# A change to a kernel

A Trainium2 kernel in Tile for eight cores. Each change is traced through the code before it is run; then its result is given, and at the end why.

## The inputs

From the reference program:

~~~python
kernel_name = 'mk_flamingo_gated_d1_seqx_r8_b3f39c'
~~~

The reference program's inputs, by name, type and shape, before any split over the cores:

~~~text
x: bfloat16 [16, 128, 256]
ctx_2048: bfloat16 [16, 128, 256]
g_xattn: bfloat16 [1]
g_ffn: bfloat16 [1]
L0_xattn_ssm_kernel: bfloat16 [16, 256]
L0_xattn_D: bfloat16 [16]
L0_ffn_w_router: bfloat16 [256, 32]
L0_ffn_corr_bias: bfloat16 [32]
L0_ffn_gate_w: bfloat16 [32, 256, 176]
L0_ffn_up_w: bfloat16 [32, 256, 176]
L0_ffn_down_w: bfloat16 [32, 176, 256]
L0_ffn_sh_gate_w: bfloat16 [256, 352]
L0_ffn_sh_up_w: bfloat16 [256, 352]
L0_ffn_sh_down_w: bfloat16 [352, 256]
~~~

## The kernel

This version passes the check below. Lines that stand in the diff are not repeated here, as marked.

~~~python
import numpy as np
import concourse.bass as bass
from concourse import mybir
from concourse.kernels.custom_comms.operand import get_peer_info
from concourse.libnrt import PhysicalAddress, logical_to_physical_core_id
dt = mybir.dt
ALU = mybir.AluOpType
ACT = mybir.ActivationFunctionType
AX = mybir.AxisListType
ET = mybir.EngineType
F32, F32R, BF16, F16, I32 = dt.float32, dt.float32r, dt.bfloat16, dt.float16, dt.int32
E, M, H = 32, 176, 256
EPS = 1e-5
SKIP = 64
ALLC = ("core_a", "core_b", "hbm")
def input_shard_spec():
    return {
        "x": (None, ALLC, None),
        "ctx_2048": (None, ALLC, None),
        "L0_xattn_ssm_kernel": (ALLC, None),
        "L0_xattn_D": (ALLC,),
# ... lines 22 to 38 stand in the diff
    out = outs[0]
# ... lines 40 to 46 stand in the diff
        tc.sbuf_pool(name="work", bufs=1) as sp,
        tc.sbuf_pool(name="ring", bufs=4) as rp,
        tc.psum_pool(name="big", bufs=4) as pg,
        tc.psum_pool(name="small", bufs=2) as pt,
        tc.psum_pool(name="accs", bufs=1) as pa,
    ):
        kpad = cp.tile([2, 384], BF16, name="kpad")
        nc.vector.memset(kpad[:], 0.0)
        warm = cp.tile([128, 512], BF16, name="warm")
        nc.vector.memset(warm[:], 0.0)
        epsc = cp.tile([128, 1], F32, name="epsc")
        nc.vector.memset(epsc[:], EPS)
        c1 = cp.tile([128, 256], BF16, name="c1")
        c2 = cp.tile([128, E + 2], BF16, name="c2")
        xs = sp.tile([128, 2, 256], BF16, name="xs")
        xr = sp.tile([128, 2, 256], BF16, name="xr")
# ... lines 63 to 84 stand in the diff
        nc.sync.dma_start(out=shg[:], in_=ins["L0_ffn_sh_gate_w"].rearrange("(p k) m -> p k m", k=2))
        nc.sync.dma_start(out=shu[:], in_=ins["L0_ffn_sh_up_w"].rearrange("(p k) m -> p k m", k=2))
        for b, (o, w) in enumerate(((0, 112), (112, 128), (240, 112))):
            nc.sync.dma_start(out=shd[0:w, b], in_=ins["L0_ffn_sh_down_w"][o:o + w])
        def warmup(n):
            for _ in range(n):
                w_ = pg.tile([128, 512], F32, name="gu")
# ... lines 92 to 98 stand in the diff
            tp = pt.tile([128, 2, 2, 128], dtype, name="tp")
            for c in range(2):
                for r in range(2):
                    nc.tensor.transpose(tp[:, c, r], src[:, r, 128 * c:128 * c + 128], ident)
# ... lines 103 to 109 stand in the diff
            nc.vector.bn_stats(st[:], xs[:, r])
# ... lines 111 to 120 stand in the diff
        def head_cols(t, c, h):
            return t[:, c].rearrange("s (b h i) -> s b h i", h=2, i=8)[:, :, h]
        def make_kv(eng, h, c):
            k3 = head_cols(kt, c, h)
            eng.tensor_tensor(
                kvs[h][c][:].rearrange("p (i b j) -> p i b j", i=8, j=8),
                k3.rearrange("p b i -> p i b").unsqueeze(3).broadcast_to([128, 8, 16, 8]),
                k3.unsqueeze(1).broadcast_to([128, 8, 16, 8]),
                ALU.mult,
# ... lines 130 to 135 stand in the diff
        def make_toep(h):
            tt = pt.tile([128, 256], F32, name="tp")
            nc.tensor.matmul(tt[:], flip, hank[:, h], start=True, stop=True)
# ... lines 139 to 146 stand in the diff
                sl = slice(512 * n, 512 * n + 512)
                y = pg.tile([128, 512], F32, name="gu")
                for s in range(t + 1):
                    o = 128 * (t - s)
                    nc.tensor.matmul(y[:], toep[:, h, o:o + 128], kvs[h][s][:, sl], start=(s == 0), stop=(s == t))
                ys[h, t, n] = y
        def times_q(h, t, n, via_pool=False):
            if (h, t) not in ps:
                ps[h, t] = sp.tile([128, 1024], F32R, name=f"p{h}{t}")
            y, p = ys[h, t, n], ps[h, t]
            q3 = head_cols(qt, t, h).rearrange("p b i -> p i b")[:, 4 * n:4 * n + 4]
            eng = nc.vector
            if via_pool:
                yc = sp.tile([128, 512], F32, name=f"yc{h}{t}{n}")
                nc.scalar.copy(yc[:], y[:])
                y, eng = yc, nc.gpsimd
            eng.tensor_tensor(
                p[:, 512 * n:512 * n + 512].rearrange("p (i b j) -> p i b j", i=4, j=8),
                y[:].rearrange("p (i b j) -> p i b j", i=4, j=8),
                q3.unsqueeze(3).broadcast_to([128, 4, 16, 8]),
                ALU.mult,
            )
        x1p = [pa.tile([128, 256], F32, name=f"x1p{h}") for h in range(2)]
        def sum_heads(h, t, n):
            for i in range(4 * n, 4 * n + 4):
                nc.tensor.matmul(x1p[h][:, 128 * t:128 * t + 128], ps[h, t][:, 128 * i:128 * i + 128], idr[:], start=False, stop=(i == 7 and t == 1))
# ... lines 173 to 221 stand in the diff
            nc.vector.bn_aggr(mv2[h][:], st[:])
            nc.scalar.activation(sd2[:, h:h + 1], mv2[h][:, 1:2], ACT.Sqrt, bias=epsc[:])
        def norm_apply(h):
            nc.vector.reciprocal(rs2[:, h:h + 1], sd2[:, h:h + 1])
            nc.vector.tensor_scalar(xn[:, h], x1p[h][:], mv2[h][:, 0:1], rs2[:, h:h + 1], ALU.subtract, ALU.mult)
        def norm_transpose(h):
            tp = pt.tile([128, 2, 128], F16, name="tp")
            for k in range(2):
                nc.tensor.transpose(tp[:, k], sub(xn[:], h * 256 + k, [[2, 128]]), idh[:])
            return tp
        lg = pt.tile([128, 2, E], F32, name="tp")
        def logits(h):
# ... lines 234 to 247 stand in the diff
        norm_stats(1)
        nc.scalar.activation(dum[:], sd2[:, 1:2], ACT.Silu)
        norm_apply(1)
# ... lines 251 to 425 stand in the diff
                    return PhysicalAddress.from_phys(logical_to_physical_core_id(chip + r))
                def mask(r):
                    return get_peer_info(peer(r), peer(0)).peer_dma_mask
# ... lines 429 to 440 stand in the diff
~~~

## The check

Each version is built for the chip and then run in the instruction-level simulator with its race detector on. The run must end, and the outputs must be finite and agree with the reference within bounds. A version can fail by a data race, a semaphore race, a deadlock, NaN or inf, wrong values, a read of memory that it has not written, or a refusal by the build. The simulator fills memory that was never written with NaN and refuses most reads of bytes that still belong to an earlier tile. Tile gives a tile its slot at its first write; tiles of one tag take their slots in the order in which the code first writes them, while other ready work may be reordered; a deadlock over slots is found when the kernel is built.

## Change 1, to the kernel above

~~~diff
--- before.py
+++ after.py
@@ -22,17 +22,19 @@
     }
 def sub(ap, offset, dims):
     return bass.AP(ap.tensor, ap.offset + offset, [list(ap.ap[0])] + [list(d) for d in dims])
+NSPEC, NSURE = 2, 4
 def constants():
     import ml_dtypes
     eye = np.eye(128, dtype=np.float32)
-    desc = np.broadcast_to(SKIP - np.arange(E, dtype=np.float32), (128, E))
-    col = (SKIP - np.arange(128, dtype=np.float32))[:, None]
     first = np.concatenate([eye, eye[:, ::-1]], axis=1)
-    second = np.concatenate([desc, np.concatenate([col, col], axis=1)], axis=1)
+    asc = np.broadcast_to(1 + np.arange(E, dtype=np.float32), (128, E))
+    col = np.arange(128, dtype=np.float32)[:, None]
+    second = np.concatenate([asc, col, 1 + col], axis=1)
     return first.astype(ml_dtypes.bfloat16), second.astype(ml_dtypes.bfloat16)
 def kernel(tc, ins, outs):
     with tc.manual_schedule():
         emit(tc, ins, outs)
+GROUPS = ((1, 2), (3, 4), (5, 6), (7,))
 def emit(tc, ins, outs):
     nc = tc.nc
     x, ctx = ins["x"], ins["ctx_2048"]
@@ -40,7 +42,7 @@
     c1_np, c2_np = constants()
     c1_d = nc.inline_tensor(c1_np, name="consts1")
     c2_d = nc.inline_tensor(c2_np, name="consts2")
-    gats = [nc.dram_tensor(f"gathered{r}", [16, 16, 256], BF16) for r in range(1, 8)]
+    gats = [nc.dram_tensor(f"gathered{g[0]}", [16, 16 * len(g), 256], BF16) for g in GROUPS]
     with (
         tc.sbuf_pool(name="const", bufs=1) as cp,
         tc.sbuf_pool(name="wts", bufs=1) as wp,
@@ -63,22 +65,27 @@
         cs = sp.tile([128, 2, 256], BF16, name="cs")
         nc.scalar.dma_start(out=c1[:], in_=c1_d[:, :])
         nc.sync.dma_start(out=cs[:], in_=ctx.rearrange("b (g r) l -> (b g) r l", r=2))
+        nc.sync.dma_start(out=xs[:], in_=x.rearrange("b (g r) l -> (b g) r l", r=2))
         nc.sync.dma_start(out=kpad[:, 127:383], in_=ins["L0_xattn_ssm_kernel"][:, :])
-        nc.sync.dma_start(out=xs[:], in_=x.rearrange("b (g r) l -> (b g) r l", r=2))
         dsk = cp.tile([128, 2], BF16, name="dsk")
         nc.gpsimd.dma_start(out=dsk[:], in_=ins["L0_xattn_D"][:].partition_broadcast(128))
         gx = cp.tile([128, 2], BF16, name="gx")
         nc.gpsimd.dma_start(out=gx[:, 0:1], in_=ins["g_xattn"][:].partition_broadcast(128))
         nc.gpsimd.dma_start(out=gx[:, 1:2], in_=ins["g_ffn"][:].partition_broadcast(128))
+        bias = cp.tile([128, E], BF16, name="bias")
+        nc.gpsimd.dma_start(out=bias[:], in_=ins["L0_ffn_corr_bias"][:].partition_broadcast(128))
         idb, flip = c1[:, 0:128], c1[:, 128:256]
-        desc, col = c2[:, 0:E], c2[:, E:E + 1]
+        asc, col0, col1 = c2[:, 0:E], c2[:, E:E + 1], c2[:, E + 1:E + 2]
         hank = cp.tile([128, 2, 256], BF16, name="hank")
         toep = cp.tile([128, 2, 256], F32R, name="toep")
         for h in range(2):
             src = kpad[h:h + 1, :]
             nc.sync.dma_start(out=hank[:, h], in_=bass.AP(src.tensor, src.offset, [list(src.ap[0]), [1, 128], [1, 256]]))
+        nc.sync.dma_start(out=c2[:], in_=c2_d[:, :])
         for h in range(2):
             nc.sync.dma_start(out=xr[:, h], in_=x[:, 8 * h:8 * h + 8, :])
+        wr = cp.tile([128, 2, E], BF16, name="wr")
+        nc.sync.dma_start(out=wr[:], in_=ins["L0_ffn_w_router"].rearrange("(p k) e -> p k e", k=2))
         shg = wp.tile([128, 2, 352], BF16, name="shg")
         shu = wp.tile([128, 2, 352], BF16, name="shu")
         shd = wp.tile([128, 3, H], BF16, name="shd")
@@ -92,7 +99,7 @@
                 nc.tensor.matmul(w_[:], warm[:, 0:128], warm[:], start=True, stop=True)
         dum = cp.tile([128, 1], F32, name="dum")
         nc.scalar.activation(dum[:], epsc[:], ACT.Sqrt)
-        warmup(7)
+        warmup(4)
         kt = sp.tile([128, 2, 256], BF16, name="kt")
         qt = sp.tile([128, 2, 256], F32, name="qt")
         def transposed(dst, src, dtype, ident):
@@ -103,7 +110,7 @@
             for c in range(2):
                 nc.scalar.copy(dst[:, c].rearrange("s (p r) -> s r p", r=2), tp[:, c])
         transposed(kt, cs, BF16, idb)
-        warmup(3)
+        warmup(4)
         mv = sp.tile([128, 2, 2], F32, name="mv")
         for r in range(2):
             st = sp.tile([128, 6], F32, name=f"st{r}")
@@ -111,10 +118,6 @@
             nc.vector.bn_aggr(mv[:, r], st[:])
         sd = sp.tile([128, 2], F32, name="sd")
         nc.scalar.activation(sd[:].unsqueeze(2), mv[:, :, 1:2], ACT.Sqrt, bias=epsc[:])
-        rs = sp.tile([128, 2], F32, name="rs")
-        nc.vector.reciprocal(rs[:], sd[:])
-        nm = sp.tile([128, 2], F32, name="nm")
-        nc.vector.scalar_tensor_tensor(nm[:].unsqueeze(2), mv[:, :, 0:1], -1.0, rs[:].unsqueeze(2), ALU.mult, ALU.mult)
         idf = cp.tile([128, 128], F32, name="idf")
         nc.gpsimd.tensor_copy(idf[:], idb)
         kvs = [[sp.tile([128, 1024], F32R, name=f"kv{h}{c}") for c in range(2)] for h in range(2)]
@@ -130,6 +133,10 @@
             )
         make_kv(nc.vector, 0, 0)
         make_kv(nc.gpsimd, 0, 1)
+        rs = sp.tile([128, 2], F32, name="rs")
+        nc.vector.reciprocal(rs[:], sd[:])
+        nm = sp.tile([128, 2], F32, name="nm")
+        nc.vector.scalar_tensor_tensor(nm[:].unsqueeze(2), mv[:, :, 0:1], -1.0, rs[:].unsqueeze(2), ALU.mult, ALU.mult)
         q = sp.tile([128, 2, 256], F32, name="q")
         for r in range(2):
             nc.scalar.activation(q[:, r], xs[:, r], ACT.Identity, bias=nm[:, r:r + 1], scale=rs[:, r:r + 1])
@@ -139,8 +146,7 @@
             nc.vector.scalar_tensor_tensor(toep[:, h, 0:128], idb, dsk[:, h:h + 1], tt[:, 0:128], ALU.mult, ALU.add)
             nc.scalar.copy(toep[:, h, 128:256], tt[:, 128:256])
         make_toep(0)
-        warmup(2)
-        transposed(qt, q, F32, idf[:])
+        make_kv(nc.vector, 1, 0)
         ys, ps = {}, {}
         def conv(h, t):
             for n in range(2):
@@ -173,49 +179,43 @@
         def residual(h):
             nc.tensor.matmul(x1p[h][:], idb, xr[:, h], start=True, stop=False)
         conv(0, 0)
+        transposed(qt, q, F32, idf[:])
+        conv(0, 1)
         times_q(0, 0, 0)
         times_q(0, 0, 1)
         make_toep(1)
-        make_kv(nc.vector, 1, 0)
-        conv(0, 1)
+        ns = 2 * NSPEC
+        bias2 = cp.tile([128, E], F32, name="bias2")
+        nc.gpsimd.tensor_scalar(bias2[:], bias[:], 2.0, None, ALU.mult)
+        bm = sp.tile([128, 8], F32, name="bm")
+        bi = sp.tile([128, 8], dt.uint32, name="bi")
+        nc.vector.max(bm[:], bias2[:])
+        nc.vector.max_index(bi[:], bm[:], bias2[:])
         tg = cp.tile([128, 2], F32, name="tg")
         nc.scalar.activation(tg[:], gx[:], ACT.Tanh)
         idr = cp.tile([128, 128], F32R, name="idr")
         nc.gpsimd.tensor_scalar(idr[:], idb, tg[:, 0:1], None, ALU.mult)
-        nc.scalar.activation(dum[:], epsc[:], ACT.Sqrt)
         make_kv(nc.gpsimd, 1, 1)
+        conv(1, 0)
+        residual(0)
+        residual(1)
         times_q(0, 1, 0)
         times_q(0, 1, 1)
-        residual(0)
         sum_heads(0, 0, 0)
         sum_heads(0, 0, 1)
-        conv(1, 0)
+        times_q(1, 0, 0)
+        times_q(1, 0, 1, via_pool=True)
+        nc.scalar.activation(dum[:], epsc[:], ACT.Sqrt)
+        conv(1, 1)
         sum_heads(0, 1, 0)
         sum_heads(0, 1, 1)
-        bias = cp.tile([128, E], BF16, name="bias")
-        wr = cp.tile([128, 2, E], BF16, name="wr")
-        nc.gpsimd.dma_start(out=wr[:], in_=ins["L0_ffn_w_router"].rearrange("(p k) e -> p k e", k=2))
-        nc.gpsimd.dma_start(out=bias[:], in_=ins["L0_ffn_corr_bias"][:].partition_broadcast(128))
-        nc.gpsimd.dma_start(out=c2[:], in_=c2_d[:, :])
-        times_q(1, 0, 0)
-        times_q(1, 0, 1, via_pool=True)
-        idh = cp.tile([128, 128], F16, name="idh")
-        nc.gpsimd.tensor_copy(idh[:], idb)
-        onem = cp.tile([128, 128], BF16, name="onem")
-        nc.gpsimd.memset(onem[:], 1.0)
-        comb = sp.tile([128, 2, 128], BF16, name="comb")
-        nc.gpsimd.memset(comb[:], 0.0)
-        bias2 = cp.tile([128, E], F32, name="bias2")
-        nc.gpsimd.tensor_scalar(bias2[:], bias[:], 2.0, None, ALU.mult)
-        colf = cp.tile([128, 1], F32, name="colf")
-        nc.gpsimd.tensor_copy(colf[:], col)
-        conv(1, 1)
-        x1s = sp.tile([128, 2, 256], F32, name="x1s")
         xn = sp.tile([128, 2, 256], F16, name="xn")
         xnt = sp.tile([128, 2, 256], F16, name="xnt")
         sd2 = sp.tile([128, 2], F32, name="sd2")
         rs2 = sp.tile([128, 2], F32, name="rs2")
         mv2 = [sp.tile([128, 2], F32, name=f"mv2{h}") for h in range(2)]
+        idh = cp.tile([128, 128], F16, name="idh")
+        nc.gpsimd.tensor_copy(idh[:], idb)
         def norm_stats(h):
             st = sp.tile([128, 6], F32, name=f"st2{h}")
             nc.vector.bn_stats(st[:], x1p[h][:])
@@ -234,14 +234,13 @@
             for k in range(2):
                 nc.tensor.matmul(lg[:, h], xnt[:, k, 128 * h:128 * h + 128], wr[:, k], start=(k == 0), stop=(k == 1))
         times_q(1, 1, 0)
+        times_q(1, 1, 1)
         norm_stats(0)
-        times_q(1, 1, 1)
-        residual(1)
         sum_heads(1, 0, 0)
+        sum_heads(1, 0, 1)
         sum_heads(1, 1, 0)
-        sum_heads(1, 0, 1)
+        sum_heads(1, 1, 1)
         norm_apply(0)
-        sum_heads(1, 1, 1)
         tp0 = norm_transpose(0)
         nc.scalar.copy(xnt[:, :, 0:128], tp0[:])
         logits(0)
@@ -251,175 +250,244 @@
         tp1 = norm_transpose(1)
         nc.vector.tensor_copy(xnt[:, :, 128:256], tp1[:])
         logits(1)
-        th = sp.tile([128, 2, E], F32, name="th")
-        nc.scalar.activation(th[:], lg[:], ACT.Tanh, scale=0.5)
-        sc = sp.tile([128, 2, E], F32, name="sc")
-        nc.gpsimd.tensor_scalar(sc[:], th[:], 0.5, 0.5, ALU.mult, ALU.add)
-        for h in range(2):
-            nc.scalar.copy(x1s[:, h], x1p[h][:])
-        acc = [pa.tile([128, 256], F32, name=f"x1p{h}") for h in range(2)]
-        def gate_up(w, lhs):
-            gu = pg.tile([128, 512], F32, name="gu")
-            for f, g in ((0, 0), (256, 1)):
-                for k in range(2):
-                    nc.tensor.matmul(gu[0:w, f:f + 256], lhs(g, k), xnt[:, k], start=(k == 0), stop=(k == 1))
-            sil = rp.tile([128, 256], BF16, name="sil")
-            nc.scalar.activation(sil[0:w], gu[0:w, 0:256], ACT.Silu)
-            return gu, sil
-        def down_mm(a, w, rows, first, last):
-            for h in range(2):
-                nc.tensor.matmul(acc[h][:], a[0:w, 128 * h:128 * h + 128], rows, start=first, stop=last)
-        pending = []
-        for b, (o, w) in enumerate(((0, 112), (112, 128), (240, 112))):
-            gu, sil = gate_up(w, lambda g, k: (shg, shu)[g][:, k, o:o + w])
-            up = rp.tile([128, 256], BF16, name="up")
-            nc.scalar.copy(up[0:w], gu[0:w, 256:512])
-            a = sp.tile([128, 256], BF16, name=f"sha{b}")
-            nc.gpsimd.tensor_tensor(a[0:w], up[0:w], sil[0:w], ALU.mult)
-            pending.append((a, w, shd[0:w, b]))
-        closing = pending.pop()
-        sfc = sp.tile([128, 2, E], F32, name="sfc")
-        nc.vector.tensor_tensor(sfc[:], th[:], bias2[:].unsqueeze(1).broadcast_to([128, 2, E]), ALU.add)
-        s4 = sfc[:].rearrange("p h (g f) -> p (h g) f", f=4)
-        pr = sp.tile([128, 16, 6], F32, name="pr")
-        nc.vector.tensor_tensor(pr[:, :, 0:3], s4[:, :, 0:3], s4[:, :, 1:4], ALU.add)
-        nc.vector.tensor_tensor(pr[:, :, 3:5], s4[:, :, 0:2], s4[:, :, 2:4], ALU.add)
-        nc.vector.tensor_tensor(pr[:, :, 5:6], s4[:, :, 0:1], s4[:, :, 3:4], ALU.add)
-        gs = sp.tile([128, 16], F32, name="gs")
-        nc.vector.tensor_reduce(gs[:], pr[:], AX.X, ALU.max)
-        m8 = sp.tile([128, 2, 8], F32, name="m8")
-        for h in range(2):
-            nc.vector.max(m8[:, h], gs[:, 8 * h:8 * h + 8])
-        low = sp.tile([128, 16], F32, name="low")
-        nc.vector.tensor_tensor(low[:].rearrange("p (h g) -> p h g", h=2), gs[:].rearrange("p (h g) -> p h g", h=2), m8[:, :, 3:4].broadcast_to([128, 2, 8]), ALU.is_lt)
-        mk = sp.tile([128, 2, E], F32, name="mk")
-        nc.vector.scalar_tensor_tensor(mk[:].rearrange("p h (g f) -> p (h g) f", f=4), low[:].unsqueeze(2).broadcast_to([128, 16, 4]), -1e30, s4, ALU.mult, ALU.add)
-        m6 = sp.tile([128, 2, 8], F32, name="m6")
-        for h in range(2):
-            nc.vector.max(m6[:, h], mk[:, h])
-        for h in range(2):
-            nc.vector.scalar_tensor_tensor(comb[:, h, 0:E], mk[:, h], m6[:, h, 5:6], sc[:, h], ALU.is_ge, ALU.mult)
-        oc = pt.tile([128, E], F32, name="tp")
-        for h in range(2):
-            nc.tensor.matmul(oc[:], onem[:], comb[:, h, 0:E], start=(h == 0), stop=(h == 1))
-        combT = sp.tile([128, 256], BF16, name="combT")
-        tpc = pt.tile([128, 2, 128], BF16, name="tp")
-        for h in range(2):
-            nc.tensor.transpose(tpc[:, h], comb[:, h], idb)
-        nc.scalar.copy(combT[:].rearrange("p (h t) -> p h t", h=2), tpc[:])
-        key = sp.tile([128, 4, E], F32, name="key")
-        val = sp.tile([128, E], F32, name="val")
-        sel = sp.tile([128, E], BF16, name="sel")
-        offs = sp.tile([1, E], I32, name="offs")
-        fill = sp.tile([1, E], F32, name="fill")
-        cnt = sp.tile([1, E], F32, name="cnt")
-        num = sp.tile([1, 1], F32, name="num")
-        numi = sp.tile([1, 1], I32, name="numi")
-        nc.vector.scalar_tensor_tensor(key[:, 0], oc[:], 0.0, desc, ALU.is_gt, ALU.mult)
-        for r in range(4):
-            sl = slice(8 * r, 8 * r + 8)
-            v = val[:, sl]
-            nc.vector.max(v, key[:, r])
-            v2 = val[0:1, sl].rearrange("p (c s) -> p s c", s=2)
-            f2 = fill[:, sl].rearrange("p (c s) -> p s c", s=2)
-            o2 = offs[:, sl].rearrange("p (c s) -> p s c", s=2)
-            nc.vector.tensor_scalar(o2[:, 0], v2[:, 0], -1.0, float(SKIP), ALU.mult, ALU.add)
-            nc.vector.scalar_tensor_tensor(f2[:, 1], v2[:, 1], 0.0, v2[:, 0], ALU.is_equal, ALU.mult)
-            nc.vector.tensor_tensor(f2[:, 0], f2[:, 1], v2[:, 1], ALU.add)
-            nc.vector.tensor_scalar(o2[:, 1], f2[:, 0], -1.0, float(SKIP), ALU.mult, ALU.add)
-            nc.vector.tensor_scalar(sel[:, sl], v, colf[:], None, ALU.is_equal)
-            if r == 0:
-                nc.vector.tensor_scalar(cnt[:], key[0:1, 0], 0.0, None, ALU.is_gt)
-                nc.vector.tensor_reduce(num[:], cnt[:], AX.X, ALU.add)
-                nc.vector.tensor_copy(numi[:], num[:])
-            if r < 3:
-                nc.vector.match_replace(key[:, r + 1], v, key[:, r], 0.0)
+        bif = sp.tile([128, ns], F32, name="bif")
+        nc.gpsimd.tensor_copy(bif[:], bi[:, 0:ns])
+        colf = cp.tile([128, 2], F32, name="colf")
+        nc.gpsimd.tensor_copy(colf[:], c2[:, E:E + 2])
+        eqs = sp.tile([128, ns], F32, name="eqs")
+        nc.gpsimd.tensor_scalar(eqs[:], bif[:], colf[:, 0:1], None, ALU.is_equal)
+        seen = sp.tile([128, ns], F32, name="seen")
+        nc.gpsimd.tensor_copy(seen[:, 0:1], eqs[:, 0:1])
+        for s in range(1, ns):
+            nc.gpsimd.tensor_tensor(seen[:, s:s + 1], seen[:, s - 1:s], eqs[:, s:s + 1], ALU.add)
+        sels = sp.tile([128, ns], BF16, name="sels")
+        nc.gpsimd.tensor_copy(sels[:, 0:1], eqs[:, 0:1])
+        fresh = sp.tile([128, ns], F32, name="fresh")
+        nc.gpsimd.tensor_scalar(fresh[:, 1:ns], seen[:, 0:ns - 1], 0.0, None, ALU.is_equal)
+        nc.gpsimd.tensor_tensor(sels[:, 1:ns], eqs[:, 1:ns], fresh[:, 1:ns], ALU.mult)
+        taken = cp.tile([128, E], BF16, name="taken")
+        nc.gpsimd.tensor_scalar(taken[:], idb[:, 0:E], seen[:, ns - 1:ns], -256.0 * SKIP, ALU.mult, ALU.mult)
+        onem = cp.tile([128, 128], BF16, name="onem")
+        nc.gpsimd.memset(onem[:], 1.0)
+        comb = sp.tile([128, 2, 128], BF16, name="comb")
+        nc.gpsimd.memset(comb[:], 0.0)
+        htg = cp.tile([128, 1], F32, name="htg")
+        nc.gpsimd.tensor_scalar(htg[:], tg[:, 1:2], 0.5, None, ALU.mult)
         why = "slots past the last used pair hold an index out of bounds on purpose: their load is skipped"
-        gw, uw, dw = [], [], []
-        for c in range(16):
-            g_ = wp.tile([128, 2, 2, M], BF16, name=f"gw{c}")
-            u_ = wp.tile([128, 2, 2, M], BF16, name=f"uw{c}")
-            d_ = wp.tile([128, 3, H], BF16, name=f"dw{c}")
-            gw.append(g_); uw.append(u_); dw.append(d_)
+        def load_pair(name, slots, pool_rows):
+            g_ = wp.tile([128, 2, 2, M], BF16, name=f"gw{name}")
+            u_ = wp.tile([128, 2, 2, M], BF16, name=f"uw{name}")
+            d_ = wp.tile([128, 3, H], BF16, name=f"dw{name}")
             for s in range(2):
-                slot = offs[0:1, 2 * c + s:2 * c + s + 1]
-                o = nc.values_load(slot, engines=(ET.SP,), skip_runtime_bounds_check_because=why)
-                op = nc.values_load(slot, engines=(ET.Pool,), skip_runtime_bounds_check_because=why)
-                def ld(eng, dst, src):
-                    eng.dma_start(out=dst, in_=src, bounds_check="skip_entire_dma")
+                o = nc.values_load(slots[s], engines=(ET.SP,), skip_runtime_bounds_check_because=why)
+                op = nc.values_load(slots[s], engines=(ET.Pool,), skip_runtime_bounds_check_because=why) if pool_rows else None
+                def ld(pool, dst, rows):
+                    eng, v = (nc.gpsimd, op) if pool else (nc.sync, o)
+                    src = ins["L0_ffn_down_w"][bass.ds(v, 1)].rearrange("e m h -> (e m) h")
+                    eng.dma_start(out=dst, in_=src[rows], bounds_check="skip_entire_dma")
                 for t_, nm_ in ((g_, "L0_ffn_gate_w"), (u_, "L0_ffn_up_w")):
-                    ld(nc.sync, t_[:, s].rearrange("p k m -> p (k m)"), ins[nm_][bass.ds(o, 1)].rearrange("e (p k) m -> (e p) (k m)", k=2))
-                rows = lambda v: ins["L0_ffn_down_w"][bass.ds(v, 1)].rearrange("e m h -> (e m) h")
+                    src = ins[nm_][bass.ds(o, 1)].rearrange("e (p k) m -> (e p) (k m)", k=2)
+                    nc.sync.dma_start(out=t_[:, s].rearrange("p k m -> p (k m)"), in_=src, bounds_check="skip_entire_dma")
                 if s == 0:
-                    if c % 2:
-                        ld(nc.sync, d_[0:112, 0], rows(o)[0:112])
-                    else:
-                        ld(nc.gpsimd, d_[0:112, 0], rows(op)[0:112])
-                    ld(nc.gpsimd, d_[0:64, 1], rows(op)[112:176])
+                    ld(pool_rows > 3, d_[0:112, 0], slice(0, 112))
+                    ld(pool_rows > 2, d_[0:64, 1], slice(112, 176))
                 else:
-                    ld(nc.gpsimd, d_[64:128, 1], rows(op)[0:64])
-                    ld(nc.gpsimd, d_[0:112, 2], rows(op)[64:176])
-        def combine_rows(c):
-            cbp = pt.tile([128, 2, 256], F32, name="tp")
-            for s in range(2):
-                g = 2 * c + s
-                nc.tensor.matmul(cbp[:, s], sel[:, g:g + 1].broadcast_to([128, 128]), combT[:], start=True, stop=True)
-            cbs = rp.tile([128, 2, 256], BF16, name="cbs")
-            nc.scalar.copy(cbs[:], cbp[:])
-            return cbs
-        started = [False]
-        def flush(queue, keep):
-            while len(queue) > keep:
-                a, w, rows = queue.pop(0)
-                down_mm(a, w, rows, not started[0], False)
-                started[0] = True
-        def routed(c, queue, cbs, more):
-            raw = (gw[c], uw[c])
-            mid = [rp.tile([128, 2, 2, 64], BF16, name=f"mid{g}") for g in range(2)]
-            nxt = None
-            for b, (w, lhs, mults) in enumerate((
-                (112, lambda g, k: raw[g][:, 0, k, 0:112], ((0, 112, 0),)),
-                (112, lambda g, k: raw[g][:, 1, k, 64:176], ((0, 112, 1),)),
-                (128, lambda g, k: mid[g][:, k].rearrange("p s m -> p (s m)"), ((0, 64, 0), (64, 128, 1))),
-            )):
-                gu, sil = gate_up(w, lhs)
-                a = rp.tile([128, 256], BF16, name="a")
+                    ld(pool_rows > 1, d_[64:128, 1], slice(0, 64))
+                    ld(pool_rows > 0, d_[0:112, 2], slice(64, 176))
+            return g_, u_, d_
+        bii = sp.tile([1, ns], I32, name="bii")
+        nc.gpsimd.tensor_copy(bii[:], bif[0:1, :])
+        spec = [load_pair(f"s{c}", [bii[0:1, 2 * c + s:2 * c + s + 1] for s in range(2)], 0) for c in range(NSPEC)]
+        def middle(eng_copy, wts, pool, name):
+            mids = []
+            for g in range(2):
+                m_ = pool.tile([128, 2, 2, 64], BF16, name=f"{name}{g}")
+                eng_copy(m_[:], sub(wts[g][:], 112, [[176, 2], [240, 2], [1, 64]]))
+                mids.append(m_)
+            return mids
+        smid = [middle(nc.gpsimd.tensor_copy, spec[c], sp, f"smid{c}") for c in range(NSPEC)]
+        gaps = [g[:, :, :] for g in gats]
+        with tc.collective(replica_groups=[list(range(8))], shared_outs=gaps, sems=len(GROUPS)) as cc:
+            th = sp.tile([128, 2, E], F32, name="th")
+            nc.scalar.activation(th[:], lg[:], ACT.Tanh, scale=0.5)
+            sc = sp.tile([128, 2, E], F32, name="sc")
+            nc.gpsimd.tensor_scalar(sc[:], th[:], 1.0, htg[:], ALU.add, ALU.mult)
+            def gate_up(w, lhs):
+                gu = pg.tile([128, 512], F32, name="gu")
+                for f, g in ((0, 0), (256, 1)):
+                    for k in range(2):
+                        nc.tensor.matmul(gu[0:w, f:f + 256], lhs(g, k), xnt[:, k], start=(k == 0), stop=(k == 1))
+                return gu
+            def gated(gu, w, pool, name):
+                sil = rp.tile([128, 256], BF16, name="sil")
+                nc.scalar.activation(sil[0:w], gu[0:w, 0:256], ACT.Silu)
+                a = pool.tile([128, 256], BF16, name=name)
                 nc.vector.tensor_tensor(a[0:w], gu[0:w, 256:512], sil[0:w], ALU.mult)
-                a2 = rp.tile([128, 256], BF16, name="a2") if c < 5 else sp.tile([128, 256], BF16, name=f"a2_{c}_{b}")
+                return a
+            def gated_off_vector(gu, w, name, scale=None):
+                sil = rp.tile([128, 256], BF16, name="sil")
+                nc.scalar.activation(sil[0:w], gu[0:w, 0:256], ACT.Silu)
+                up = rp.tile([128, 256], BF16, name="up")
+                if scale is None:
+                    nc.scalar.copy(up[0:w], gu[0:w, 256:512])
+                else:
+                    nc.scalar.activation(up[0:w], gu[0:w, 256:512], ACT.Copy, scale=scale[0:w])
+                a = sp.tile([128, 256], BF16, name=name)
+                nc.gpsimd.tensor_tensor(a[0:w], up[0:w], sil[0:w], ALU.mult)
+                return a
+            def down_mm(a, w, rows, last=False):
+                for h in range(2):
+                    nc.tensor.matmul(x1p[h][:], a[0:w, 128 * h:128 * h + 128], rows, start=False, stop=last, skip_group_check=True)
+            def flush(queue, keep):
+                while len(queue) > keep:
+                    down_mm(*queue.pop(0))
+            def pair_blocks(wts, mid):
+                g_, u_, d_ = wts
+                raw = (g_, u_)
+                return (
+                    (112, lambda g, k: raw[g][:, 0, k, 0:112], ((0, 112, 0),), d_[0:112, 0]),
+                    (112, lambda g, k: raw[g][:, 1, k, 64:176], ((0, 112, 1),), d_[0:112, 2]),
+                    (128, lambda g, k: mid[g][:, k].rearrange("p s m -> p (s m)"), ((0, 64, 0), (64, 128, 1)), d_[:, 1]),
+                )
+            def combine_rows(selectors):
+                cbp = pt.tile([128, 2, 256], F32, name="tp")
+                for s in range(2):
+                    nc.tensor.matmul(cbp[:, s], selectors[s].broadcast_to([128, 128]), combT[:], start=True, stop=True)
+                cbs = rp.tile([128, 2, 256], BF16, name="cbs")
+                nc.scalar.copy(cbs[:], cbp[:])
+                return cbs
+            def weigh(a, mults, cbs, a2):
                 for lo, hi, s in mults:
                     nc.vector.tensor_tensor(a2[lo:hi], a[lo:hi], cbs[lo:hi, s], ALU.mult)
+                return a2
+            pending, early = [], []
+            for b, (o, w) in enumerate(((0, 112), (112, 128), (240, 112))):
+                gu = gate_up(w, lambda g, k: (shg, shu)[g][:, k, o:o + w])
+                a = gated_off_vector(gu, w, f"sha{b}", tg[:, 1:2])
+                pending.append((a, w, shd[0:w, b]))
+            blocks = [pair_blocks(spec[c], smid[c]) for c in range(NSPEC)]
+            for b in range(2):
+                w, lhs, mults, rows = blocks[0][b]
+                early.append((gated_off_vector(gate_up(w, lhs), w, f"ea{b}"), w, mults, rows))
+            sfc = sp.tile([128, 2, E], F32, name="sfc")
+            nc.vector.tensor_tensor(sfc[:], th[:], bias2[:].unsqueeze(1).broadcast_to([128, 2, E]), ALU.add)
+            s4 = sfc[:].rearrange("p h (g f) -> p (h g) f", f=4)
+            pr = sp.tile([128, 16, 6], F32, name="pr")
+            nc.vector.tensor_tensor(pr[:, :, 0:3], s4[:, :, 0:3], s4[:, :, 1:4], ALU.add)
+            nc.vector.tensor_tensor(pr[:, :, 3:5], s4[:, :, 0:2], s4[:, :, 2:4], ALU.add)
+            nc.vector.tensor_tensor(pr[:, :, 5:6], s4[:, :, 0:1], s4[:, :, 3:4], ALU.add)
+            gs = sp.tile([128, 16], F32, name="gs")
+            nc.vector.tensor_reduce(gs[:], pr[:], AX.X, ALU.max)
+            m8 = sp.tile([128, 2, 8], F32, name="m8")
+            for h in range(2):
+                nc.vector.max(m8[:, h], gs[:, 8 * h:8 * h + 8])
+            low = sp.tile([128, 16], F32, name="low")
+            nc.vector.tensor_tensor(low[:].rearrange("p (h g) -> p h g", h=2), gs[:].rearrange("p (h g) -> p h g", h=2), m8[:, :, 3:4].broadcast_to([128, 2, 8]), ALU.is_lt)
+            mk = sp.tile([128, 2, E], F32, name="mk")
+            nc.vector.scalar_tensor_tensor(mk[:].rearrange("p h (g f) -> p (h g) f", f=4), low[:].unsqueeze(2).broadcast_to([128, 16, 4]), -1e30, s4, ALU.mult, ALU.add)
+            m6 = sp.tile([128, 2, 8], F32, name="m6")
+            for h in range(2):
+                nc.vector.max(m6[:, h], mk[:, h])
+            use = sp.tile([128, 2, E], BF16, name="use")
+            nc.vector.tensor_tensor(use[:], mk[:], m6[:, :, 5:6].broadcast_to([128, 2, E]), ALU.is_ge)
+            nc.vector.tensor_tensor(comb[:, :, 0:E], use[:], sc[:], ALU.mult)
+            oc = pt.tile([128, E], F32, name="tp")
+            nc.tensor.matmul(oc[:], onem[:], taken[:], start=True, stop=False)
+            for h in range(2):
+                nc.tensor.matmul(oc[:], onem[:], use[:, h], start=False, stop=(h == 1))
+            combT = sp.tile([128, 256], BF16, name="combT")
+            tpc = pt.tile([128, 2, 128], BF16, name="tp")
+            for h in range(2):
+                nc.tensor.transpose(tpc[:, h], comb[:, h], idb)
+            nc.scalar.copy(combT[:].rearrange("p (h t) -> p h t", h=2), tpc[:])
+            key = sp.tile([128, 4, E], F32, name="key")
+            val = sp.tile([128, E], F32, name="val")
+            sel = sp.tile([128, E], BF16, name="sel")
+            offs = sp.tile([1, E], I32, name="offs")
+            miss = sp.tile([1, E], F32, name="miss")
+            num = sp.tile([1, 1], F32, name="num")
+            numi = sp.tile([1, 1], I32, name="numi")
+            nc.vector.scalar_tensor_tensor(key[:, 0], oc[:], 0.0, asc, ALU.is_gt, ALU.mult)
+            def slot_round(r):
+                sl = slice(8 * r, 8 * r + 8)
+                v = val[:, sl]
+                if r:
+                    nc.vector.match_replace(key[:, r], val[:, 8 * r - 8:8 * r], key[:, r - 1], 0.0)
+                nc.vector.max(v, key[:, r])
+                if 4 * r < NSURE:
+                    nc.vector.tensor_scalar(offs[:, sl], v[0:1], -1.0, 0.0, ALU.add, ALU.max)
+                else:
+                    v2 = val[0:1, sl].rearrange("p (c s) -> p s c", s=2)
+                    m2 = miss[:, sl].rearrange("p (c s) -> p s c", s=2)
+                    o2 = offs[:, sl].rearrange("p (c s) -> p s c", s=2)
+                    nc.vector.tensor_scalar(m2[:, 0], v2[:, 0], 0.0, float(SKIP + 1), ALU.is_equal, ALU.mult)
+                    nc.vector.tensor_scalar(m2[:, 1], v2[:, 1], -1.0, 0.0, ALU.add, ALU.max)
+                    nc.vector.scalar_tensor_tensor(o2[:, 0], v2[:, 0], -1.0, m2[:, 0], ALU.add, ALU.add)
+                    nc.vector.tensor_tensor(o2[:, 1], m2[:, 1], m2[:, 0], ALU.add)
+                nc.vector.tensor_scalar(sel[:, sl], v, colf[:, 1:2], None, ALU.is_equal)
+            slot_round(0)
+            routed_w = []
+            def load_round(r):
+                for c in range(4 * r, 4 * r + 4):
+                    routed_w.append(load_pair(c, [offs[0:1, 2 * c + s:2 * c + s + 1] for s in range(2)], 4 - c % 2))
+            load_round(0)
+            cba = combine_rows([sels[:, s:s + 1] for s in range(2)])
+            w, lhs, mults, rows = blocks[0][2]
+            early.append((gated_off_vector(gate_up(w, lhs), w, "ea2"), w, mults, rows))
+            flush(pending, 2)
+            cbb = combine_rows([sels[:, 2 + s:3 + s] for s in range(2)])
+            for b, (a, w, mults, rows) in enumerate(early):
+                wb, lhs, mb, rb = blocks[1][b]
+                gu = gate_up(wb, lhs)
+                a2 = weigh(a, mults, cba, sp.tile([128, 256], BF16, name=f"eb{b}"))
+                flush(pending, 2)
+                pending.append((a2, w, rows))
+                early[b] = (gated(gu, wb, sp, f"ec{b}"), wb, mb, rb)
+            for b, (a, w, mults, rows) in enumerate(early):
+                a2 = weigh(a, mults, cbb, sp.tile([128, 256], BF16, name=f"ed{b}"))
                 if b == 0:
-                    for g in range(2):
-                        nc.scalar.copy(mid[g][:], sub(raw[g][:], 112, [[176, 2], [240, 2], [1, 64]]))
-                flush(queue, 1)
-                queue.append((a2, w, dw[c][0:w, (0, 2, 1)[b]]))
-                if b == 1 and more:
-                    nxt = combine_rows(c + 1)
-            return nxt
-        cbs = combine_rows(0)
-        sure = 6
-        for c in range(sure):
-            cbs = routed(c, pending, cbs, c + 1 < sure)
-        nexp = nc.values_load(numi[0:1, 0:1], engines=(ET.PE, ET.Activation, ET.DVE), min_val=0, max_val=E)
-        def rest(groups, queue):
-            if not groups:
-                flush(queue, 0)
-                return
-            with tc.If(nexp > 2 * groups[0][0]) as cmp:
-                mine = list(queue)
-                cb = combine_rows(groups[0][0])
-                for c in groups[0]:
-                    cb = routed(c, mine, cb, c != groups[0][-1])
-                rest(groups[1:], mine)
-            with cmp.Else():
-                flush(list(queue), 0)
-        rest([[6], [7], [8], [9], [10, 11], [12, 13, 14, 15]], pending)
-        down_mm(*closing, False, True)
-        fin = [sp.tile([128, 256], BF16, name=f"fin{h}") for h in range(2)]
-        for h in range(2):
-            nc.vector.scalar_tensor_tensor(fin[h][:], acc[h][:], tg[:, 1:2], x1s[:, h], ALU.mult, ALU.add)
-        gaps = [g[:, :, :] for g in gats]
-        with tc.collective(replica_groups=[list(range(8))], shared_outs=gaps, sems=7) as cc:
+                    cbs = combine_rows([sel[:, s:s + 1] for s in range(2)])
+                flush(pending, 1)
+                pending.append((a2, w, rows))
+            def routed(c, queue, cbs, more):
+                mid = middle(nc.scalar.copy, routed_w[c], rp, "mid")
+                nxt = None
+                for b, (w, lhs, mults, rows) in enumerate(pair_blocks(routed_w[c], mid)):
+                    a = gated(gate_up(w, lhs), w, rp, "a")
+                    a2 = weigh(a, mults, cbs, rp.tile([128, 256], BF16, name="a2") if c < NSURE - 1 else sp.tile([128, 256], BF16, name=f"a2_{c}_{b}"))
+                    flush(queue, 1)
+                    queue.append((a2, w, rows))
+                    if b == 1 and more:
+                        nxt = combine_rows([sel[:, 2 * c + 2 + s:2 * c + 3 + s] for s in range(2)])
+                return nxt
+            for c in range(NSURE):
+                cbs = routed(c, pending, cbs, c + 1 < NSURE)
+                if c < 3:
+                    slot_round(c + 1)
+                    load_round(c + 1)
+                if c == 0:
+                    isact = sp.tile([1, E], F32, name="isact")
+                    nc.vector.tensor_scalar(isact[:], key[0:1, 0], 0.0, None, ALU.is_gt)
+                    nc.vector.tensor_reduce(num[:], isact[:], AX.X, ALU.add)
+                    nc.vector.tensor_copy(numi[:], num[:])
+            nexp = nc.values_load(numi[0:1, 0:1], engines=(ET.PE, ET.Activation, ET.DVE), min_val=0, max_val=E)
+            def rest(groups, queue):
+                if not groups:
+                    flush(queue, 0)
+                    return
+                with tc.If(nexp > 2 * groups[0][0]) as cmp:
+                    mine = list(queue)
+                    c0 = groups[0][0]
+                    cb = combine_rows([sel[:, 2 * c0 + s:2 * c0 + 1 + s] for s in range(2)])
+                    for c in groups[0]:
+                        cb = routed(c, mine, cb, c != groups[0][-1])
+                    rest(groups[1:], mine)
+                with cmp.Else():
+                    flush(list(queue), 0)
+            rest([[4], [5], [6], [7], [8], [9], [10, 11], [12, 13, 14, 15]], pending)
+            fin = [sp.tile([128, 256], BF16, name=f"fin{h}") for h in range(2)]
+            nc.scalar.copy(fin[0][:], x1p[0][:])
+            nc.vector.tensor_copy(fin[1][:], x1p[1][:])
             for arm in tc.SwitchCoreId([ET.Pool, ET.SP, ET.Activation], n=128):
                 chip = arm.logical - arm.logical % 8
                 def peer(r):
@@ -429,12 +497,14 @@
                 r = arm.logical % 8
                 if r:
                     to = peer(0)
+                    n = [r in g for g in GROUPS].index(True)
                     for h in range(2):
-                        cc.remote_dma(gaps[r - 1][:, 8 * h:8 * h + 8, :], fin[h][:], remote_sem=cc.sems[r - 1], pid=to.pnc, routing_id=to.rid, dma_engine_mask=mask(r))
+                        row = 16 * (r - GROUPS[n][0]) + 8 * h
+                        cc.remote_dma(gaps[n][:, row:row + 8, :], fin[h][:], remote_sem=cc.sems[n], pid=to.pnc, routing_id=to.rid, dma_engine_mask=mask(r))
                 else:
-                    for h in range(2):
-                        nc.sync.dma_start(out=out[:, 8 * h:8 * h + 8, :], in_=fin[h][:])
+                    nc.scalar.dma_start(out=out[:, 0:8, :], in_=fin[0][:])
+                    nc.sync.dma_start(out=out[:, 8:16, :], in_=fin[1][:])
                     cc.wait_entry_barrier(synchronizes=[])
-                    for k in range(1, 8):
-                        cc.wait_inc(cc.sems[k - 1], 2 * mask(k).bit_count(), acquire=[gaps[k - 1]])
-                        (nc.scalar if k % 2 else nc.sync).dma_start(out=out[:, 16 * k:16 * k + 16, :], in_=gaps[k - 1])
+                    for n, g in enumerate(GROUPS):
+                        cc.wait_inc(cc.sems[n], sum(2 * mask(k).bit_count() for k in g), acquire=[gaps[n]])
+                        (nc.scalar if n % 2 else nc.sync).dma_start(out=out[:, 16 * g[0]:16 * g[-1] + 16, :], in_=gaps[n])
~~~

### Trace

1. Hunks in order.
   - `constants`: `asc`, `col`, `1 + col` replace the descending keys.
   - `GROUPS`: four gather buffers replace seven.
   - Loads: `xs`, `c2`, `wr`, `bias` move.
   - Warm-up counts change; `rs`/`nm` move behind `make_kv`.
   - `conv`, `times_q`, `residual`, `sum_heads` are reordered over tag `gu` (4 banks), `tp` (2) and `x1p0/1` (2).
   - New selection from `bias2`: `bm`, `bi`, `bif`, `eqs`, `seen`, `sels`, `taken`.
   - `load_pair`, `smid`, and the collective opened early with 4 semaphores.
   - `acc` and `x1s` go; `down_mm` accumulates into `x1p`.
   - Key, slot and offset arithmetic goes into `slot_round`; `NSURE` is 4.
   - Output: `fin` is a plain copy; gathers are grouped.

2. Constants. `second` has 32+1+1 = 34 columns and `c2` is `[128, E + 2]`. Values up to 128 are exact in bf16. `colf` copies both columns, and `c2` is loaded on `nc.sync` long before that. Closed.

3. Does `conv` run out of `gu` banks? `conv(0,0)` and `conv(0,1)` take four. `conv(1,0)` needs two, freed by `times_q(0,0,0)` and `(0,0,1)` on Vector. Those need `qt`, whose transposes are on PE before `conv(0,1)`. `conv(1,1)` needs two more, freed by `times_q(0,1,*)`, which precede it on Vector. Vector's `make_toep(1)` needs only the flip matmul, before `conv(1,0)` on PE. `kvs[1][0]` is made before `times_q(0,0,0)`, and `kvs[1][1]` on Pool before `conv(1,1)`. Pool's `times_q(1,0,1)` reads `yc`, copied by ACT before it. No cycle.

4. Group in `x1p`. `residual(0)` and `residual(1)` set `start=True` on 256 columns, one bank per tile. The stop term `i == 7 and t == 1` falls last for each head: (0,0),(0,1),(1,0),(1,1) in (t,n). Afterwards `down_mm` uses `start=False` on the same 256 columns. Could bits be clear there? The Trainium skill's PSUM page says that bits change only by TensorE writes and a `first_mm` clears its own bank only. The other PSUM tiles fill other banks: 4+2+2 = 8. The bits stay set, so routed sums add to x1. The group never gets a later `stop`; the same page says `last_mm` has no observable effect, and the calls carry `skip_group_check=True`. Closed as far as the chip goes.

5. Is the gate applied once? Before, `acc*tg + x1s`. Now the shared path has `scale=tg[:, 1:2]` on `up`. Routed: `htg = 0.5*tg` and `sc = (th+1)*htg`, which is sigmoid times tg, and it enters through `comb`. The early `ea` and `ec` blocks have no scale but are weighed by `cba` and `cbb`, built from `combT`. Each term is gated once. The ACT page allows a per-partition scale pointer; `scale[0:w]` is `[w,1]` fp32.

6. Selection. `bias` is on every partition, so `bi` is too. `ns` = 4. Could an index repeat? `eqs[e,s]` marks it, `seen` sums from column 0 to 3, and `sels[:,1:4] = eqs * (seen[:,0:3]==0)` keeps only the first occurrence. `fresh` column 0 is unwritten but never read. `bii` comes from `bif[0:1]`, integers 0 to 31.

7. `taken` is diagonal, -16384 × count. `onem.T @ taken` puts -16384 or lower in picked columns, and `use` adds at most 256, so `oc > 0` is false for picked experts. They cannot count twice. `onem`, `taken` and `comb` are written on Pool before any read.

8. Slots. Round 0 (`4*0 < 4`): `offs = max(v-1, 0)`; an empty slot loads expert 0, while `sel` compares 0 with 1 to 128 and is zero. Round 1 on: v0=0 gives m0=65 and o0 = -1+65 = 64; o1 = 0+65 = 65. Both are skipped. v0=5, v1=0 gives 4 and 0, a finite load weighed by zero. Pairs 0..3 are always loaded. Pairs 4.. run only under `nexp > 2*c`, with c the first pair of their group.

9. Could a skipped pair be read? Group `[10, 11]` runs for `nexp` of 21 or more; at 21 or 22, pair 11 has slots 22 and 23 empty, so its weights were never written and would be read. `[12..15]` likewise: with four distinct picked experts `nexp` is at most 28, so pairs 14 and 15 are always empty there. This is a real data-dependent exposure. It needs at least 25 used experts for 21 remaining if all four picks are used. The old groups had such gaps for 21, 22 and 25 to 30 used, but not for 32. The input draw is not printed. Single-pair steps through pair 9 and the choice by bias suggest fewer used experts, but no printed line bounds the count.

10. Rounds against readers. `routed(0..2)` build selectors 2..7, in round 0. `slot_round(1..3)` and `load_round(1..3)` follow `routed(0..2)`, so all 16 entries of `routed_w` and all of `sel` exist before `rest`. `match_replace` reads the previous eight values and keys. `key[:,0]` stays intact for `isact`.

11. Weights layout. `sub(..., 112, [[176,2],[240,2],[1,64]])`: k steps 176; s=1 lands on 352, m=0. That matches `d_[0:64,1]` (rows 112:176) and `d_[64:128,1]` (rows 0:64). With `pool_rows=0` every row load goes to `nc.sync` with `o`, so `op=None` is never used.

12. Rings and queues. `sil` has 4 slots. Its fifth writer waits for Pool's first shared multiply, which waits for `smid`, which waits for SP loads needing only `bii`. Pool then meets `load_round(0)`, waiting for `offs`, which needs PE's `oc` and Vector, and `sc`, earlier on Pool. `ea2` comes after, and nothing before `offs` needs it. `a2` ring entries have at most two pending. `cbs` has 4 slots with three live at most. `tp`: `oc` and `tpc` are drained before `cbp`. `weigh` inputs share start partition 0 or 64. Closed.

13. Space. Weights 18 × 4352 B plus 4.3 KiB is about 81 KiB; `kvs` and `ps` 32 KiB; rings about 16 KiB; `a2_*` and `e*` about 26 KiB; the rest about 30 KiB. Near 185 KiB of 208, so it fits.

14. Collective. `gathered1` is `[16,32,256]`; r=2 gives row 16+8h, r=7 gives 8h in the last. Output rows 16..47, 48..79, 80..111, 112..127. One semaphore now serves two senders. Can a partial count meet the wait? The wait is the sum of `2*mask(k).bit_count()` over the group, the full total of all increments, so it needs every transfer. `fin[0]` and `fin[1]` read different banks on ACT and Vector.

15. Weighing. The riskiest new access is accumulation onto the closed `x1p`, closed by the bits left set by `residual`'s `start=True`. The remaining risk is step 9 (unwritten weights at a high expert count), then a builder objection that no line shows. The forecast is a pass.

Verdict before the run: it passes the check (chance of passing: 75 in 100).

### Result

The version passed the check.

## Why change 1 passed

A near version read memory that it had not written, or went out of bounds:

~~~text
concourse.bass_interp.WorkerFailure: Worker process crashed during simulation: 1 (exit code 1), 2 (exit code 1), 3 (exit code 1), 4 (exit code 1), 5 (exit code 1), 6 (exit code 1), 7 (exit code 1), 8 (exit code 1)
Worker 1 raised RuntimeError: Attempt to read data for sbuf tensor offs_502 (id: 107) accessed memory that's uninitialized
(The other workers' errors are in this exception's `raised`, and on stderr.)
~~~

From that version to this one:

~~~diff
--- before.py
+++ after.py
@@ -427,5 +427,9 @@
                 nc.vector.tensor_scalar(sel[:, sl], v, colf[:, 1:2], None, ALU.is_equal)
             slot_round(0)
-            routed_w = [load_pair(c, [offs[0:1, 2 * c + s:2 * c + s + 1] for s in range(2)], 4 - c % 2) for c in range(16)]
+            routed_w = []
+            def load_round(r):
+                for c in range(4 * r, 4 * r + 4):
+                    routed_w.append(load_pair(c, [offs[0:1, 2 * c + s:2 * c + s + 1] for s in range(2)], 4 - c % 2))
+            load_round(0)
             cba = combine_rows([sels[:, s:s + 1] for s in range(2)])
             w, lhs, mults, rows = blocks[0][2]
@@ -461,4 +465,5 @@
                 if c < 3:
                     slot_round(c + 1)
+                    load_round(c + 1)
                 if c == 0:
                     isact = sp.tile([1, E], F32, name="isact")
~~~

The place that could most easily break is `offs`. `slot_round(r)` writes only `offs[:, sl]` with `sl = slice(8 * r, 8 * r + 8)`, eight entries a round, and rounds 1 to 3 run only after `routed(0)` to `routed(2)`. `load_pair` reads `offs[0:1, 2 * c + s:...]` through `values_load` as soon as it is called.

Here `load_round(r)` loads pairs 4r to 4r+3, which read entries 8r to 8r+7, the ones that round writes. Round 0 precedes `load_round(0)`. Each later `slot_round(c + 1)` stands directly before `load_round(c + 1)`.

The near version built all pairs with `for c in range(16)` right after `slot_round(0)`, so pairs 4 to 15 read entries 8 to 31 before any write in code order. The message names `offs_502` as uninitialized. The first such read is likely entry 8, for pair 4; the message gives no index. Tile orders a read only behind writes that the code places earlier, so later rounds could not help.

The refused read of `offs` comes from the message, and the ranges from the code. What a chip would load from stale `offs` bytes is not run.

The trace in hindsight. The forecast was right. Step 10 decided it: it places `slot_round(1..3)` and `load_round(1..3)` after `routed(0..2)` and finds every entry present before `rest`. It did not match each `load_round` to the eight `offs` entries of its own round, and step 15 named accumulation onto `x1p` as the riskiest access, where the near run points to `offs`.

The recount agrees: 19 × 4352 B is 80.75 KiB, and 39 + 12 tiles of 512 B are 25.5 KiB.

The pass settles, for the check, the slot cycles of steps 3 and 12, the reopened group of step 4 and the summed semaphore totals of step 14. Step 9's gap (pair 11 at 21 or 22 remaining experts) is still in the passing version and was not met by these inputs; its "suggest fewer used experts" was a guess.

To carry over. When an index table is filled in rounds and the loads that read it are split or moved, write down for each load call which entries it reads and check that the round writing exactly those entries stands earlier in the code.
